# A change to a kernel

A Trainium2 kernel in raw Bass. Each change is traced through the code before it is run; then its result is given, and at the end why.

## The inputs

From the reference program:

~~~python
kernel_name = 'mk_early_fusion_d1_tok_img768_r4_1eea0d'
~~~

The reference program's inputs, by name, type and shape:

~~~text
x: float32 [16, 3, 128, 128]
txt: float32 [16, 32, 192]
L0_tok_patch_w: float32 [192, 3, 16, 16]
L0_tok_patch_b: float32 [192]
L0_tok_ln_g: float32 [192]
L0_tok_ln_b: float32 [192]
L0_tok_qkv_w: float32 [192, 576]
L0_tok_qkv_b: float32 [576]
L0_tok_proj_w: float32 [192, 192]
L0_tok_proj_b: float32 [192]
L0_tok_ff1_w: float32 [192, 768]
L0_tok_ff1_b: float32 [768]
L0_tok_ff2_w: float32 [768, 192]
L0_tok_ff2_b: float32 [192]
L0_attn_ln1_g: float32 [192]
L0_attn_ln1_b: float32 [192]
L0_attn_in_proj_w: float32 [192, 768]
L0_attn_conv_w: float32 [384, 4]
L0_attn_conv_b: float32 [384]
L0_attn_out_proj_w: float32 [384, 192]
L0_attn_ln2_g: float32 [192]
L0_attn_ln2_b: float32 [192]
L0_attn_qkv_w: float32 [192, 576]
L0_attn_qkv_b: float32 [576]
L0_attn_attn_proj_w: float32 [192, 192]
L0_attn_attn_proj_b: float32 [192]
L0_attn_ln3_g: float32 [192]
L0_attn_ln3_b: float32 [192]
L0_attn_ffn1_w: float32 [192, 768]
L0_attn_ffn1_b: float32 [768]
L0_attn_ffn2_w: float32 [768, 192]
L0_attn_ffn2_b: float32 [192]
L0_ffn_qkv_w: float32 [192, 2304]
L0_ffn_qkv_b: float32 [2304]
L0_ffn_q_norm_w: float32 [64]
L0_ffn_q_norm_b: float32 [64]
L0_ffn_k_norm_w: float32 [64]
L0_ffn_k_norm_b: float32 [64]
L0_ffn_wg_w: float32 [192, 10]
L0_ffn_wg0_w: float32 [192, 2]
L0_ffn_wg1_w: float32 [192, 2]
L0_ffn_proj_w: float32 [768, 192]
L0_ffn_proj_b: float32 [192]
~~~

## The kernel

This version passes the check below. Parts that the changes do not touch are left out, as marked.

~~~python
from collections import namedtuple
from contextlib import ExitStack
import numpy as np
import concourse.bass as bass
from concourse import mybir
F32 = mybir.dt.float32
ACT = mybir.ActivationFunctionType
ALU = mybir.AluOpType
AX = mybir.AxisListType
I32 = mybir.dt.int32
B, CH, IMG, P = 16, 3, 128, 16
D, F, NH = 192, 768, 12
NI, NT = (IMG // P) ** 2, 32
N = NI + NT
GS = 4
NG = B // GS
HC = 96
TA, TB = GS * NI, GS * N
# ... lines 19 to 34 left out
STEPS_TEXT = """
    d_en:0 d_em:0 d_x0:0=7 warm.0=3 a_bc=5 a_en:1 d_f1.0:0=2 a_em:1=5 d_f2.0:0=1 d_h2.0:0 a_tb=5 a_x0:1=0 d_qk:0=3
    a_f1.0:1=5 d_e.0:0 d_s.0:0 d_v:0=4 a_f2.0:1 d_s.1:0=5 d_pt.0:0=1 a_h2.0:1=4 d_o.0:0=3 d_e.1:0 d_pt.1:0=1 a_qk:1
    d_ot.0:0 a_wc.0 d_o.1:0=3 d_ot.1:0=3 a_e.0:1 d_pr:0 a_s.0:1=1 d_f1.1:0=4 a_e.1:1 a_wc.1 a_s.1:1=0 d_f2.1:0
    d_h2.1:0 a_pt.0:1 d_ht:0=0 a_v:1 a_o.0:1 a_pt.1:1 d_u:0=0 a_wc.2 a_ot.0:1=7 a_o.1:1=3 d_in.0:0 a_pb a_ot.1:1
    d_cv.0:0 d_cv.1:0 a_pr:1 d_in.1:0=2 d_cv.2:0 d_gt.0:0 a_f1.1:1 d_gt.1:0 d_gt.2:0 d_out.0:0=4 d_out.1:0
    d_out.2:0=1 a_f2.1:1=3 a_h2.1:1=5 b_u.1:0 a_ht:1=2 b_qk:0 a_u:1 b_v:0=2 b_e.0:0 b_s.0:0 warm.1=3 b_s.1:0 b_e.1:0
    b_n.0:0 b_n.1:0 a_in.0:1 b_pt.0:0=4 b_s.2:0 b_o.0:0=5 b_e.2:0 b_pt.1:0=3 b_e.3:0 a_cv.0:1 b_n.2:0 b_s.3:0=1
    a_cv.1:1 b_o.1:0 b_pt.2:0 b_n.3:0 a_in.1:1 b_o.2:0 b_pt.3:0=4 a_cv.2:1 b_pr.0:0=0 a_gt.0:1 b_pr.1:0=3 a_gt.1:1
    b_o.3:0=1 a_gt.2:1 b_pr.2:0=2 a_out.0:1 b_u.2:0 a_out.1:1=1 b_f1.0:0=5 b_f1.1:0=0 a_wc.3 a_out.2:1=3 b_f2.0:0
    b_f2.1:0 b_f2.2:0=2 warm.2=7 c_u:0=3 b_u.1:1=0 c_g:0=6 a_en:2 b_qk:1 a_em:2 b_s.0:1 b_v:1 a_x0:2 b_e.0:1
    b_s.1:1=5 b_e.1:1 b_n.0:1 a_f1.0:2 b_pt.0:1 b_n.1:1 a_f2.0:2=7 b_s.2:1 b_e.2:1 b_o.0:1 a_h2.0:2=7 b_n.2:1
    b_pt.1:1=2 a_qk:2=0 b_s.3:1 b_o.1:1 b_pr.0:1=0 b_e.3:1 b_pt.2:1=2 a_s.0:2 a_e.0:2 b_o.2:1 b_n.3:1 a_v:2=0
    a_pt.0:2=2 a_s.1:2=5 b_pt.3:1=2 a_o.0:2=7 a_e.1:2 b_pr.1:1 a_pt.1:2 b_o.3:1=7 a_ot.0:2 a_o.1:2 c_qk.0:0=3
    a_ot.1:2=6 c_qk.1:0 a_pr:2 b_pr.2:1=6 c_qt.0:0 c_qk.2:0 c_qt.1:0 c_v.0:0 a_f1.1:2 c_s.0:0 a_f2.1:2 b_u.2:1
    c_s.1:0 c_n.0:0 c_e.0:0 c_e.1:0 b_f1.0:1 c_n.1:0 b_f1.1:1=2 a_h2.1:2 b_f2.0:1 c_pt.0:0 a_ht:2 b_f2.1:1=1
    b_f2.2:1 c_v.1:0=5 c_qt.2:0 a_u:2=6 c_o.0:0 c_pt.1:0 c_s.2:0=5 c_e.2:0 c_s.3:0 c_v.2:0 c_e.3:0 c_n.2:0 a_in.0:2
    a_in.1:2=0 c_o.1:0 a_cv.0:2 c_v.3:0 c_n.3:0 c_pt.2:0=1 a_gt.0:2 a_cv.1:2 c_pr.0:0=0 c_o.2:0=3 c_pt.3:0=0
    a_cv.2:2 a_gt.1:2 c_pr.1:0=5 c_o.3:0 a_gt.2:2 a_out.0:2 a_out.1:2 a_out.2:2 c_pr.2:0 c_u:1=3 b_u.1:2=0 c_g:1=6
    a_en:3 b_qk:2 a_em:3 b_s.0:2 b_v:2 a_x0:3 b_e.0:2 b_s.1:2=5 b_e.1:2 b_n.0:2 a_f1.0:3 b_pt.0:2 b_n.1:2 a_f2.0:3=7
    b_s.2:2 b_e.2:2 b_o.0:2 a_h2.0:3=7 b_n.2:2 b_pt.1:2=2 a_qk:3=0 b_s.3:2 b_o.1:2 b_pr.0:2=0 b_e.3:2 b_pt.2:2=2
    a_s.0:3 a_e.0:3 b_o.2:2 b_n.3:2 a_v:3=0 a_pt.0:3=2 a_s.1:3=5 b_pt.3:2=2 a_o.0:3=7 a_e.1:3 b_pr.1:2 a_pt.1:3
    b_o.3:2=7 a_ot.0:3 a_o.1:3 c_qk.0:1=3 a_ot.1:3=6 c_qk.1:1 a_pr:3 b_pr.2:2=6 c_qt.0:1 c_qk.2:1 c_qt.1:1 c_v.0:1
    a_f1.1:3 c_s.0:1 a_f2.1:3 b_u.2:2 c_s.1:1 c_n.0:1 c_e.0:1 c_e.1:1 b_f1.0:2 c_n.1:1 b_f1.1:2=2 a_h2.1:3 b_f2.0:2
    c_pt.0:1 a_ht:3 b_f2.1:2=1 b_f2.2:2 c_v.1:1=5 c_qt.2:1 a_u:3=6 c_o.0:1 c_pt.1:1 c_s.2:1=5 c_e.2:1 c_s.3:1
    c_v.2:1 c_e.3:1 c_n.2:1 a_in.0:3 a_in.1:3=0 c_o.1:1 a_cv.0:3 c_v.3:1 c_n.3:1 c_pt.2:1=1 a_gt.0:3 a_cv.1:3
    c_pr.0:1=0 c_o.2:1=3 c_pt.3:1=0 a_cv.2:3 a_gt.1:3 c_pr.1:1=5 c_o.3:1 a_gt.2:3 a_out.0:3 a_out.1:3 a_out.2:3
    c_pr.2:1 b_u.1:3=2 b_qk:3=4 warm.3 b_s.0:3=2 b_s.1:3 b_n.0:3 b_e.0:3 b_e.1:3 e_u:2=1 b_v:3 b_pt.0:3 b_n.1:3
    b_s.2:3=1 b_o.0:3=7 b_pt.1:3 b_s.3:3=4 b_e.2:3 b_e.3:3 b_n.2:3 b_n.3:3 e_qk.0:2 b_o.1:3=5 e_v.0:2 b_pt.2:3=0
    b_pr.0:3 b_o.2:3 b_pt.3:3=1 b_pr.1:3=4 b_o.3:3 b_pr.2:3=5 e_qt.0:2 e_g:2=3 b_u.2:3=6 e_qk.1:2=0 e_qk.2:2
    b_f1.0:3 b_f1.1:3=5 e_qt.1:2 e_s.0:2 e_s.1:2 e_n.0:2 e_e.0:2 b_f2.0:3 e_e.1:2 b_f2.1:3 e_qt.2:2=3 e_v.1:2=0
    e_n.1:2 e_pt.0:2 e_s.2:2 e_o.0:2=2 e_v.2:2 e_pt.1:2=2 e_e.2:2 e_s.3:2=5 e_n.2:2 e_o.1:2=0 e_e.3:2 e_v.3:2
    e_pr.0:2 e_n.3:2 e_pt.2:2=1 b_f2.2:3 e_o.2:2=0 e_pt.3:2 e_pr.1:2 e_o.3:2 e_pr.2:2=3 c_u:3 c_g:3=7 c_qk.0:3
    c_qk.1:3=3 c_qk.2:3 c_v.0:3=3 c_qt.0:3=5 c_qt.1:3=2 c_s.0:3=5 c_e.0:3 c_s.1:3 c_e.1:3 c_n.0:3 c_v.1:3=6 c_n.1:3
    c_qt.2:3 c_pt.0:3 c_s.2:3 c_o.0:3=6 c_n.2:3 c_pt.1:3 c_e.2:3 c_v.2:3=6 c_s.3:3 c_o.1:3=6 c_v.3:3=0 c_pr.0:3
    c_e.3:3 c_pt.2:3=4 c_o.2:3 c_pt.3:3 c_n.3:3 c_pr.1:3 c_o.3:3 c_pr.2:3=6
# ... lines 71 to 75 left out
        word, _, group = word.partition(":")
        name, _, k = word.partition(".")
        order.append((name, int(k or 0), int(group or 0)))
        if bank:
            placed[order[-1]] = int(bank)
    return order, placed
ORDER, PLACED = units(STEPS_TEXT)
PSUM_BANKS = 8
BANKS = {"a_em": 1, "a_x0": 1, "a_f1": 3, "a_f2": 1, "a_h2": 1, "a_qk": 2, "a_v": 1, "a_s": 2, "a_pt": 2,
         "a_o": 1, "a_ot": 1, "a_pr": 1, "a_ht": 3, "a_u": 2, "a_in": 3, "a_out": 1, "b_u": 2, "c_u": 2, "b_qk": 3, "b_v": 2, "a_pb": 1, "a_tb": 1, "a_bc": 1, "heat": 1,
         "b_s": 3, "b_pt": 3, "b_o": 1, "b_pr": 1, "b_f1": 3, "b_f2": 1, "c_g": 1, "c_qk": 3, "c_qt": 3,
         "c_v": 2, "c_s": 3, "c_pt": 3, "c_o": 2, "c_pr": 1, "warm": 1}
READ_BY = {
    "a_em": lambda k: [("a_emb", 1)], "a_x0": lambda k: [("x0T", 2)], "a_f1": lambda k: [("a_h", 6 * k + 6)],
    "a_h2": lambda k: [("hT", 3) if k else ("x1T", 3)],
    "a_f2": lambda k: [("hT", 1) if k else ("x1T", 1)], "a_qk": lambda k: [("a_qkT", 4)],
    "a_v": lambda k: [("a_vB", 1)], "a_s": lambda k: [("a_sub", 2 * k + 2)], "a_pt": lambda k: [("a_pT", k + 1)],
    "a_o": lambda k: [("a_on", 2 * k + 2)], "a_ot": lambda k: [("a_oT", k + 1)], "a_pr": lambda k: [("x2T", 1)],
    "a_ht": lambda k: [("h_tm", 1)], "a_u": lambda k: [("x_lnT", 2)], "b_u": lambda k: [("lnT", 2 * k)],
    "c_u": lambda k: [("c_T", 2)],
    "a_in": lambda k: [("in_rows", k + 1)], "a_out": lambda k: [("x1_tm", k + 1)],
    "b_qk": lambda k: [("b_qT", 2), ("b_kB", 4)], "a_pb": lambda k: [("proj_b", 1)], "a_tb": lambda k: [("tproj_b", 1)], "a_bc": lambda k: [("bias_cols", 1)],
    "heat": lambda k: [], "b_v": lambda k: [("b_vB", 1)],
    "b_s": lambda k: [("b_sub", 2 * k + 2)], "b_pt": lambda k: [("b_pT", k + 1)], "b_o": lambda k: [("b_oT", k + 1)],
    "b_pr": lambda k: [("x2_tm", k + 1)], "b_f1": lambda k: [("b_h", k + 1)],
    "b_f2": lambda k: [("h2_tm", k + 1)], "c_g": lambda k: [("g_step", 4)], "c_qk": lambda k: [("qk_raw", k + 1)],
    "c_qt": lambda k: [("c_qkT", k + 1)], "c_v": lambda k: [("c_v", k + 1)], "c_s": lambda k: [("c_sub", 2 * k + 2)],
    "c_pt": lambda k: [("c_pT", k + 1)], "c_o": lambda k: [("c_oT", k + 1)],
    "c_pr": lambda k: [("out_tm", k + 1)], "warm": lambda k: [],
}
ONCE = ("a_bc", "a_tb", "a_pb", "a_wc")
TWIN = {"d": "a", "e": "c"}
TWIN_NAME = {"d": "early_", "e": "late_"}
def plain(name):
    return TWIN.get(name[0], name[0]) + name[1:]
for twin, chain in TWIN.items():
# ... lines 112 to 117 stand in the diff
        here, used = {}, dict.fromkeys(range(PSUM_BANKS), -1)
        for n, unit in enumerate(ORDER):
            if unit[0] not in BANKS:
                continue
            wide = BANKS[unit[0]]
            free = min(range(PSUM_BANKS - wide + 1), key=lambda b: max(used[b + x] for x in range(wide)))
            first = self.bank[unit] = PLACED.get(unit, free)
            taken = range(first, first + wide)
            self.over[unit] = sorted({here[b] for b in taken if b in here})
            for b in taken:
                here[b], used[b] = unit, n
PLACES = PsumPlaces()
PER_A = {
    "x_in": 16, "txt_in": 48, "a_emb": 1, "a_moments": 4, "a_root": POWER_STEPS, "a_xn": 2, "x0T": 2,
    "a_h": 12, "x1T": 3, "a_qkT": 4, "a_kB": 4, "a_vB": 1, "a_sub": 4, "a_exp": 2, "a_pT": 2,
    "a_on": 4, "a_oT": 2, "x2T": 1, "hT": 3,
    "h_tm": 1, "x_stats": 12, "x_root": 2 * POWER_STEPS + 1, "x_u": 6, "y_tm": 3, "x_lnT": 2,
    "in_rows": 2, "conv": 12, "conv_act": 3, "gate": 3, "x1_tm": 3, "pad": 1,
}
PER_B = {
    "ln_stats": 12, "ln_root": 2 * POWER_STEPS, "ln_u": 6, "lnT": 4,
    "b_qT": 2, "b_kB": 4, "b_mid": 4, "proj_b": 1, "tproj_b": 1, "bias_cols": 1,
    "b_vB": 1, "b_sub": 8, "b_exp": 4, "b_pT": 4, "b_w": 12, "b_oT": 4, "x2_tm": 3,
    "hx": 2, "b_h": 2, "h2_tm": 3,
}
PER_C = {
    "c_T": 2, "h2b": 1, "g_step": 23, "g_exp": 1, "gates": 2, "sq": 3, "qk_raw": 3, "ss": 3, "qk_root": 3 * ROOT_STEPS,
    "qkn": 3,
    "c_qkT": 3, "c_v": 4, "c_mid": 4, "c_sub": 8, "c_exp": 4, "c_pT": 4, "c_w": 16, "c_oT": 4, "out_tm": 3, "out_dma": 16,
}
def filled(name):
    return "filled_" + name
for name_ in BANKS:
    if name_ not in ("warm", "heat") and name_[0] not in TWIN:
        of_chain = PER_A if name_[0] == "a" and name_ not in ONCE else PER_C if name_[0] == "c" else PER_B
        of_chain[filled(name_)] = len({unit[1] for unit in ORDER if unit[0] == name_})
PER_GROUP = {**PER_A, **PER_B, **PER_C, **{"early_" + n_: k for n_, k in PER_A.items()},
             **{"late_" + n_: k for n_, k in PER_C.items()}}
TO_SP = (filled("a_em"), filled("a_ht"))
LATEST = ("x1_tm", "x_u", "x_stats", "x_root", filled("a_out"))
SHARED = {**{n_: "early_" + early for n_, early in zip(PER_C, [n_ for n_ in PER_A if n_ not in TO_SP])},
          **{"late_" + n_: before for n_, before in zip(PER_C, [n_ for n_ in PER_A if n_ not in LATEST])}}
def base(name):
    if name not in SHARED:
        return 0
    before = SHARED[name]
    return PER_GROUP[before] * (1 if before.startswith("early_") else NG - 1)
def done_before(chain, group):
    return {"a": group - 1, "b": group, "c": min(group, NG - 2), "d": 0, "e": 0}[chain]
XSide = namedtuple("XSide", "x_in a_emb a_bn a_mv a_root x0T x2T a_h a_kB x1T a_qT a_kT a_p a_pT a_vB a_max a_rec a_on a_oT h_tm "
                            "xr u xpad cv sz bn mv root")
YSide = namedtuple("YSide", "cT c_qT c_kT c_v pr pT c_oT out_rows gates")
def program(nc, xT, txtT, patchT, ident, peT, mask, prio, vec96, vec128, patch_b, tok_ff1, tok_ff2, tok_qkv, tok_proj,
            in_proj, out_proj, qkv, attn_proj, ffn1, ffn2, ffn2_b, cqkv, cproj, cproj_b, cgate, out):
    ctx = ExitStack()
    with ctx:
# ... lines 174 to 226 left out
        n_vB = GS * NH // 2 * 2 * (HD + 1)
# ... lines 228 to 235 left out
        a_vB, = cut(side_wide, (GS, NH // 2, 2 * (HD + 1)), at=F // 128 * TA)
# ... lines 237 to 241 left out
        hT, = cut(side_hT, (2, GS, N))
# ... lines 243 to 256 left out
        n0, n1 = DI // 128 * GS * (N + KC - 1), DI // 128 * TB
        xpad = attn[:, 0:n0].rearrange("p (c s t) -> p c s t", c=DI // 128, s=GS)
        cv = attn[:, n0:n0 + n1].rearrange("p (c s t) -> p c s t", c=DI // 128, s=GS)
# ... lines 260 to 264 left out
        heads = sb("heads", [128, 4 * TB + GS * NH * 2 * HD])
        b_qT = heads[:, 0:2 * TB].rearrange("p (c t) -> p c t", c=2)
        b_oT = heads[0:HC + 1, 2 * TB:4 * TB].rearrange("p (c t) -> p c t", c=2)
        b_vB = heads[0:N, 4 * TB:].rearrange("p (s h d) -> p s h d", s=GS, h=NH)
# ... lines 269 to 273 left out
        pr = sb("pr", [N, 2, NH * N])
# ... lines 275 to 277 left out
        rec = sb("rec", [N, 2, NH])
        gr = sb("gr", [N, 2, NH])
# ... lines 280 to 287 left out
        gsm = sb("gsm", [N, 12, GS, EXPERTS + 4])
        gates = sb("gates", [N, GS, 2, NH // 2])
# ... lines 290 to 293 left out
        y_main = YSide(cT, c_qT, c_kT, c_v, pr, pT, c_oT, out_rows, gates)
        e_x1T, e_qT, e_kT, e_p = cut(squares, (2, TA), (2, TA), (2, TA), (2, NH * NI))
        e_emb, = cut(squares, (TILES_A, D), at=6 * TA)
        e_xpad, e_cv, e_h_tm = cut(squares, (DI // 128, GS, N + KC - 1), (DI // 128, GS, N), (TILES_B, D))
# ... lines 298 to 302 left out
        e_vB, e_on = cut(side_c, (GS, NH // 2, 2 * (HD + 1)), (D,))
# ... lines 304 to 307 left out
        l_gates, = cut(e_small, (GS, 2, NH // 2), rows=N, at=TILES_A * 10 + 4 * NH + 12 * TILES_B)
# ... lines 309 to 322 left out
        S = {}
        for name in PER_GROUP:
# ... lines 325 to 340 left out
        class Where:
            def __init__(self, chain, group, first=False):
                self.chain, self.group, self.first = chain, group, first
                ahead = {"a": 2, "d": 2, "b": 1, "c": 0, "e": 0}[chain]
                self.a = done_before("d" if chain == "d" else "a", min(group + 2 - ahead, NG))
                self.b = min(group + 1 - ahead, NG - 1) if chain != "d" else 0
                self.c = done_before(chain, group) if ahead == 0 else group - ahead
                self.S = {name: S[self.own(name)] for name in S}
                self.x = x_early if chain == "d" or (chain == "b" and group == 0) else x_main
                self.y = y_late if chain == "e" else y_main
            def unit(self, unit):
                if unit[0] in ONCE or unit[0] in ("warm", "heat"):
                    return (*unit, 0)
                return (self.chain + unit[0][1:], unit[1], self.group)
            def own(self, name):
                twins = {"d": PER_A, "e": PER_C}.get(self.chain, {})
                return TWIN_NAME[self.chain] + name if name in twins else name
            def upto(self, name, group, k=None):
                return upto(self.own(name), group, k)
            def count(self, unit):
                if unit[0] in ONCE:
                    return 0
                return {"a": self.a, "b": self.b, "c": self.c}[unit[0][0]]
        def upto(name, group, k=None):
            return base(name) + group * PER_GROUP[name] + (PER_GROUP[name] if k is None else k)
# ... lines 366 to 370 left out
        def reads_before(w, unit, *own):
            most = {w.own(name): upto(w.own(name), w.count(unit), k) for name, k in own}
# ... lines 373 to 377 left out
        def fill_count(w, unit):
            return w.upto(filled(unit[0]), w.count(unit), unit[1] + 1 - FIRST_K.get(unit[0], 0))
        def fill_sem(w, unit):
            return w.S[filled(unit[0])]
        def run(eng, steps):
            views, seen_warm = {}, False
            for name, k, group in ORDER:
                if plain(name) not in steps:
                    continue
                single = name in ONCE or name in ("warm", "heat")
                chain, of = ("a", 1) if single else (name[0], group)
                first = (chain, of) in (("d", 0), ("a", 1), ("b", 0), ("c", 0))
                if name == "warm":
                    first, seen_warm = not seen_warm, True
                if (chain, of, first) not in views:
                    views[chain, of, first] = Where(chain, of, first)
                steps[plain(name)](views[chain, of, first], k)
# ... lines 395 to 422 left out
        def text(eng, group, done):
            for rows, part, src_rows, src_part in ((slice(0, HC), 0, slice(0, HC), 0),
                                                   (slice(HC, 128), 0, slice(0, 128 - HC), 1),
                                                   (slice(0, 64), 1, slice(128 - HC, HC), 1)):
                eng.dma_start(hT[rows, part, :, NI:N], txtT[group, src_rows, src_part]).then_inc(done, 16)
# ... lines 428 to 430 left out
        def _(sp):
# ... lines 432 to 451 left out
            sp.dma_start(last_row[:, :], cqkv[HC - 1:HC, 1, :].to_broadcast([128, 3 * NH * HD2]))\
# ... lines 453 to 460 left out
            sp.dma_start(last_gate[:, :], cgate[HC - 1:HC, 1, :].to_broadcast([128, EXPERTS + 4]))\
# ... lines 462 to 470 left out
            def a_ht(w, _):
                if w.chain == "d":
                    return
                if w.group == 1:
                    sp.wait_ge(S["early_" + filled("a_ht")], upto("early_" + filled("a_ht"), 0))
                else:
                    sp.wait_ge(w.S[filled("a_ht")], w.upto(filled("a_ht"), w.a - 1))
                text(sp, w.group, w.S["txt_in"])
            run(sp, {"a_em": a_em, "a_ht": a_ht})
# ... lines 480 to 482 left out
        def _(pe):
# ... lines 484 to 531 left out
            def a_em(w, _):
# ... lines 533 to 536 left out
                for tile in range(TILES_A):
                    for j in range(KP):
                        if w.chain == "d" and tile == 0 and j % 2 == 0:
# ... lines 540 to 603 left out
            def a_v(w, _):
# ... lines 605 to 611 left out
                for kc in range(2):
                    for s in range(GS):
                        tokens = slice(s * NI, (s + 1) * NI)
                        for odd in range(2):
                            rows = slice(64 * odd, 64 * odd + 64)
                            r = rows if kc else slice(0, 128)
                            m = pe.matmul(t[rows, s * HC:(s + 1) * HC], w.x.x1T[r, kc, tokens], wv[r, kc, odd],
                                          start=(kc == 0 and s == 0), stop=(kc == 1 and s == GS - 1))
                m.then_inc(fill_sem(w, ("a_v", 0)), 1)
            def a_s(w, t2):
                for sem_read, value in reads_before(w, ("a_s", t2)):
                    pe.wait_ge(sem_read, value)
                t = slot(w, ("a_s", t2)).rearrange("p b n -> p (b n)")
# ... lines 625 to 632 left out
                m.then_inc(fill_sem(w, ("a_s", t2)), 1)
# ... lines 634 to 675 left out
            def a_ht(w, _):
                for sem_read, value in reads_before(w, ("a_ht", 0)):
                    pe.wait_ge(sem_read, value)
                t = slot(w, ("a_ht", 0))
# ... lines 680 to 685 left out
                m.then_inc(fill_sem(w, ("a_ht", 0)), 1)
# ... lines 687 to 708 left out
            def c_u(w, _):
                for sem_read, value in reads_before(w, ("c_u", 0)):
                    pe.wait_ge(sem_read, value)
                t = slot(w, ("c_u", 0))
# ... lines 713 to 715 left out
                m.then_inc(fill_sem(w, ("c_u", 0)), 1)
# ... lines 717 to 735 left out
            def a_out(w, tile):
                for sem_read, value in reads_before(w, ("a_out", tile)):
# ... lines 738 to 741 left out
                tm_product(w, ("a_out", tile), w.x.cv.rearrange("p c s t -> p c (s t)"), w_out, DI // 128)
# ... lines 743 to 751 left out
            def b_v(w, _):
# ... lines 753 to 758 left out
                split_product([t[0:N, s % 2, s // 2 * D:(s // 2 + 1) * D] for s in range(GS)],
# ... lines 760 to 778 left out
            def turn_p(w, unit, s):
                t = slot(w, unit)
                for h in range(NH):
                    m = pe.transpose(t[0:N, h // 4, (h % 4) * N:(h % 4 + 1) * N], w.y.pr[:, s % 2, h * N:(h + 1) * N],
# ... lines 783 to 801 left out
            def b_pr(w, tile):
                for sem_read, value in reads_before(w, ("b_pr", tile), ("b_oT", samples_of(tile))):
                    pe.wait_ge(sem_read, value)
                t = slot(w, ("b_pr", tile))
# ... lines 806 to 809 left out
                chunks(t[:, 0:D], lambda kc, k: b_oT[0:k, kc, tile * 128:(tile + 1) * 128],
                       lambda kc, k: w_proj[0:k, kc, :], fill_sem(w, ("b_pr", tile)))
# ... lines 812 to 821 left out
            def b_f2(w, tile):
                for sem_read, value in reads_before(w, ("b_f2", tile)):
# ... lines 824 to 827 left out
                tm_product(w, ("b_f2", tile), b_h, w_ff2, F // 128, halves="b_h")
            def c_g(w, _):
# ... lines 830 to 835 left out
                split_product([t[0:N, s * k14:(s + 1) * k14] for s in range(GS)],
                              lambda s, kc, r: w.y.cT[r, kc, s * N:(s + 1) * N],
                              lambda s, kc, r: w_cgate[r, kc, :], fill_sem(w, ("c_g", 0)), (0,) * GS, [0] * GS)
# ... lines 839 to 885 left out
            def c_o(w, s):
                for sem_read, value in reads_before(w, ("c_o", s), ("c_pT", s + 1), ("c_v", min(s + 2, GS))):
# ... lines 888 to 911 left out
            run(pe, {"warm": warm, "heat": heat, "a_bc": a_bc, "a_em": a_em, "a_x0": a_x0, "a_f1": a_f1, "a_h2": a_h2, "a_tb": a_tb,
                          "a_f2": a_f2, "a_qk": a_qk, "a_v": a_v, "a_s": a_s,
                          "a_pt": a_pt, "a_o": a_o, "a_ot": a_ot, "a_pr": a_pr, "a_ht": a_ht, "a_u": a_u,
                          "b_u": b_u, "c_u": c_u, "a_in": a_in, "a_out": a_out, "b_qk": b_qk, "a_pb": a_pb, "b_v": b_v, "b_s": b_s, "b_pt": b_pt, "b_o": b_o,
                          "b_pr": b_pr, "b_f1": b_f1, "b_f2": b_f2, "c_g": c_g, "c_qk": c_qk,
# ... lines 917 to 919 left out
        def _(act):
# ... lines 921 to 952 left out
            def a_v(w, _):
                act.wait_ge(fill_sem(w, ("a_v", 0)), fill_count(w, ("a_v", 0)))
                t = slot(w, ("a_v", 0))
                for odd in range(2):
                    r = slice(64 * odd, 64 * odd + 64)
                    src = t[r, 0:GS * HC].rearrange("p (s n d) -> p s n d", s=GS, d=HD)
# ... lines 959 to 974 left out
            def a_ht(w, _):
                act.wait_ge(fill_sem(w, ("a_ht", 0)), fill_count(w, ("a_ht", 0)))
                t = slot(w, ("a_ht", 0))
# ... lines 978 to 992 left out
            def c_u(w, _):
                act.wait_ge(fill_sem(w, ("c_u", 0)), fill_count(w, ("c_u", 0)))
                act.activation(w.y.cT[:, 0, :], slot(w, ("c_u", 0))[:, 0, 0:TB], ACT.Copy).then_inc(w.S["c_T"], 1)
            def a_in(w, j):
                act.wait_ge(fill_sem(w, ("a_in", j)), fill_count(w, ("a_in", j)))
                t = slot(w, ("a_in", j))
                if j == 0:
                    for c in range(3):
                        m = act.activation(w.x.xpad[:, c, :, KC - 1:], t[:, c, 0:TB].rearrange("p (s t) -> p s t", s=GS),
# ... lines 1002 to 1031 left out
            def numerators(w, stage, s, head):
                act.wait_ge(w.S[stage + "_sub"], w.upto(stage + "_sub", w.count(stage), 2 * s + 2))
                act.activation(w.y.pr[:, s % 2, :], w.y.pr[:, s % 2, :], ACT.Exp, scale=head ** -0.5)\
                   .then_inc(w.S[stage + "_exp"], 1)
            def turned(w, stage, s):
                act.wait_ge(fill_sem(w, (stage + "_pt", s)), fill_count(w, (stage + "_pt", s)))
                t = slot(w, (stage + "_pt", s))
                act.activation(w.y.pT[:, :, :].rearrange("p (b h) t -> p b (h t)", b=3), t[0:N, :, 0:4 * N], ACT.Copy)\
                   .then_inc(w.S[stage + "_pT"], 1)
# ... lines 1041 to 1054 left out
            def c_qk(w, tile):
# ... lines 1056 to 1059 left out
                if tile == 1 and w.chain == "c" and w.group < 2:
# ... lines 1061 to 1095 left out
            run(act, {"c_pr": c_pr, "a_f1": a_f1, "a_qk": a_qk, "a_v": a_v, "a_e": a_e, "a_pt": a_pt,
                           "a_ot": a_ot, "a_ht": a_ht, "a_u": a_u, "b_u": b_u, "c_u": c_u, "a_in": a_in, "a_cv": a_cv, "b_qk": b_qk, "b_v": b_v,
# ... lines 1098 to 1103 left out
        def _(dve):
# ... lines 1105 to 1120 left out
            def powered(w, name, group, done, starts):
                for start in starts:
                    start().then_inc(w.S[name], 1)
                dve.wait_ge(w.S[name], w.upto(name, group, done + len(starts) + 1))
            def inverse_root(w, tile, n, name, group, done, start):
                x, y, t = (tile[:, r, 0:n] for r in range(3))
                count = [done]
                def ordered(ins):
                    ins.then_inc(w.S[name], 1)
                    count[0] += 1
                    dve.wait_ge(w.S[name], w.upto(name, group, count[0]))
                ordered(start())
                ordered(dve.tensor_scalar(y.bitcast(I32), x.bitcast(I32), 1, None, ALU.logical_shift_right))
                ordered(dve.tensor_scalar(y.bitcast(I32), y.bitcast(I32), -1.0, float(ROOT_SEED), ALU.mult, ALU.add))
                ordered(dve.tensor_tensor(t, y, y, ALU.mult))
                ordered(dve.scalar_tensor_tensor(out=t, in0=t, scalar=-0.5, in1=x, op0=ALU.mult, op1=ALU.mult))
                ordered(dve.scalar_tensor_tensor(out=y, in0=t, scalar=1.5, in1=y, op0=ALU.add, op1=ALU.mult))
                ordered(dve.tensor_tensor(t, y, y, ALU.mult))
                ordered(dve.tensor_tensor(t, t, x, ALU.mult))
                ordered(dve.scalar_tensor_tensor(out=t, in0=t, scalar=-10.0 / 3.0, in1=t, op0=ALU.add, op1=ALU.mult))
                ordered(dve.scalar_tensor_tensor(out=y, in0=t, scalar=5.0, in1=y, op0=ALU.add, op1=ALU.mult))
            def a_en(w, _):
                dve.wait_ge(fill_sem(w, ("a_em", 0)), fill_count(w, ("a_em", 0)))
                t = slot(w, ("a_em", 0))
                pb = w_patch_b[:, :].unsqueeze(1).to_broadcast([128, TILES_A, D])
# ... lines 1146 to 1158 left out
                for n in range(TILES_A):
                    dve.tensor_scalar(w.x.a_emb[:, n, :], w.x.a_emb[:, n, :], w.x.a_mv[:, n, 0:1], w.x.a_root[:, 1, n:n + 1],
                                      ALU.subtract, ALU.mult).then_inc(w.S["a_xn"], 1)
            def a_x0(w, _):
                dve.wait_ge(fill_sem(w, ("a_x0", 0)), fill_count(w, ("a_x0", 0)))
                t = slot(w, ("a_x0", 0)).rearrange("p (c s t) -> p c s t", c=2, s=GS)
                for c in range(2):
                    pe_c = w_pe[:, c, :].unsqueeze(1).to_broadcast([128, GS, NI])
                    m = dve.scalar_tensor_tensor(out=w.x.x0T[:, c, :].rearrange("p (s t) -> p s t", s=GS),
                                                 in0=t[:, c], scalar=split_col("tok_g", c), in1=pe_c, op0=ALU.mult,
                                                 op1=ALU.add).then_inc(w.S["x0T"], 1)
            def by_sample(ap):
                return ap.rearrange("p (s t) -> p s t", s=GS)
# ... lines 1172 to 1196 left out
            def a_s(w, t2):
                dve.wait_ge(fill_sem(w, ("a_s", t2)), fill_count(w, ("a_s", t2)))
                t = slot(w, ("a_s", t2)).rearrange("p b n -> p (b n)")[:, 0:NH * NI].rearrange("p (h k) -> p h k", k=NI)
                dve.tensor_reduce(w.x.a_max[:, t2, :], t, AX.X, ALU.max).then_inc(w.S["a_sub"], 1)
                dve.wait_ge(w.S["a_sub"], w.upto("a_sub", w.a, 2 * t2 + 1))
                mb = w.x.a_max[:, t2, :].unsqueeze(2).to_broadcast([128, NH, NI])
                dve.tensor_tensor(w.x.a_p[:, t2, :].rearrange("p (h k) -> p h k", k=NI), t, mb, ALU.subtract)\
                   .then_inc(w.S["a_sub"], 1)
            def a_o(w, t2):
# ... lines 1206 to 1209 left out
                dve.tensor_tensor(w.x.a_on[:, :].rearrange("p (h d) -> p h d", h=NH), t[:, :, 0:HD],
                                  w.x.a_rec[:, t2, :].unsqueeze(2).to_broadcast([128, NH, HD]), ALU.mult)\
# ... lines 1212 to 1227 left out
            def variance_after(w):
                return dve.tensor_scalar(w.x.root["x_root"][:, 0, TILES_B:2 * TILES_B], w.x.mv["x_mv"][:, :, 1], 1.0 + EPS,
                                         EPS * EPS, ALU.mult, ALU.add)
            def normalise(w, name, dst, src, mean, scale):
                for tile in range(TILES_B):
                    dve.tensor_scalar(dst[:, tile, :], src[:, tile, :], mean[:, tile, 0:1], scale[:, tile:tile + 1],
                                      ALU.subtract, ALU.mult).then_inc(w.S[name], 1)
            def a_ht(w, _):
                dve.wait_ge(fill_sem(w, ("a_ht", 0)), fill_count(w, ("a_ht", 0)))
                t = slot(w, ("a_ht", 0))
# ... lines 1238 to 1246 left out
            def a_u(w, _):
                dve.wait_ge(fill_sem(w, ("a_u", 0)), fill_count(w, ("a_u", 0)))
                t = slot(w, ("a_u", 0))
                dve.tensor_scalar(xlT[:, 1, :], t[:, 1, 0:TB], split_col("ln1_g", 1), split_col("ln1_b", 1),
                                  ALU.mult, ALU.add).then_inc(w.S["x_lnT"], 1)
            def b_u(w, n):
                dve.wait_ge(fill_sem(w, ("b_u", n)), fill_count(w, ("b_u", n)))
                t = slot(w, ("b_u", n))
                dve.tensor_scalar(bT[:, 1, :], t[:, 1, 0:TB], split_col(f"ln{n + 1}_g", 1),
                                  split_col(f"ln{n + 1}_b", 1), ALU.mult, ALU.add).then_inc(w.S["lnT"], 1)
            def c_u(w, _):
                dve.wait_ge(fill_sem(w, ("c_u", 0)), fill_count(w, ("c_u", 0)))
                dve.tensor_scalar(w.y.cT[:, 1, :], slot(w, ("c_u", 0))[:, 1, 0:TB], ones_row[:, 1:2], ones_row[:, 0:1],
                                  ALU.mult, ALU.add).then_inc(w.S["c_T"], 1)
# ... lines 1261 to 1264 left out
            def a_cv(w, c):
# ... lines 1266 to 1269 left out
                for n in range(KC):
                    tap = KC - 1 - n
                    src = w.x.xpad[:, c, :, tap:tap + N]
                    if n == 0:
                        m = dve.tensor_scalar(w.x.cv[:, c], src, col128("conv_w", c * KC + tap), col128("conv_b", c),
                                              ALU.mult, ALU.add)
                    else:
                        dve.wait_ge(w.S["conv"], w.upto("conv", w.a, c * KC + n))
                        m = dve.scalar_tensor_tensor(out=w.x.cv[:, c], in0=src, scalar=col128("conv_w", c * KC + tap),
                                                     in1=w.x.cv[:, c], op0=ALU.mult, op1=ALU.add)
                    m.then_inc(w.S["conv"], 1)
            def a_gt(w, c):
                dve.wait_ge(w.S["in_rows"], w.upto("in_rows", w.a))
                dve.wait_ge(w.S["conv_act"], w.upto("conv_act", w.a, c + 1))
                dve.tensor_tensor(w.x.cv[:, c], w.x.cv[:, c], w.x.sz[:, c, :].rearrange("p (s t) -> p s t", s=GS), ALU.mult)\
                   .then_inc(w.S["gate"], 1)
            def residual(w, unit, name, x):
                dve.wait_ge(fill_sem(w, unit), fill_count(w, unit))
                t = slot(w, unit)
                tile = unit[1]
                dve.tensor_tensor(x[:, tile, :], t[:, 0:D], x[:, tile, :], ALU.add).then_inc(w.S[name], 1)
                dve.wait_ge(w.S[name], w.upto(name, w.count(unit), tile + 1))
            def a_out(w, tile):
                dve.wait_ge(w.S["y_tm"], w.upto("y_tm", w.a, tile + 1))
                residual(w, ("a_out", tile), "x1_tm", w.x.xr)
                statistics(w, "x_stats", w.x.xr[:, tile, :], tile)
                if tile == TILES_B - 1:
                    moments(w, "x_stats", "x_mv", w.a, 1)
                    powered(w, "x_root", w.a, POWER_STEPS + 1, [lambda: variance(w, "x_mv", "x_root")])
                    normalise(w, "x_u", w.x.u, w.x.xr, w.x.mv["x_mv"], w.x.root["x_root"][:, 1, 0:TILES_B])
            def sum_and_norm(w, unit, name, x, n):
                residual(w, unit, name, x)
                statistics(w, "ln_stats", x[:, unit[1], :], unit[1])
                if unit[1] == TILES_B - 1:
                    moments(w, "ln_stats", "ln_mv", w.b, n)
                    powered(w, "ln_root", w.b, n * POWER_STEPS, [lambda: variance(w, "ln_mv", "ln_root")])
                    normalise(w, "ln_u", u2, x, w.x.mv["ln_mv"], w.x.root["ln_root"][:, 1, 0:TILES_B])
            def less_max(w, stage, s):
                dve.wait_ge(fill_sem(w, (stage + "_s", s)), fill_count(w, (stage + "_s", s)))
                t = slot(w, (stage + "_s", s))[0:N, :, 0:4 * N].rearrange("p b (h k) -> p b h k", k=N)
                mx = smax[:, s % 2, :].rearrange("p (b h) -> p b h", b=3)
                dve.tensor_reduce(mx, t, AX.X, ALU.max).then_inc(w.S[stage + "_sub"], 1)
                dve.wait_ge(w.S[stage + "_sub"], w.upto(stage + "_sub", w.count(stage), 2 * s + 1))
                dve.tensor_tensor(w.y.pr[:, s % 2, :].rearrange("p (b h k) -> p b h k", b=3, k=N), t,
                                  mx.unsqueeze(3).to_broadcast([N, 3, 4, N]), ALU.subtract)\
                   .then_inc(w.S[stage + "_sub"], 1)
            def weights(w, stage, s):
# ... lines 1317 to 1322 stand in the diff
                dve.wait_ge(w.S[done], w.upto(done, w.count(stage), steps * s + 2))
                factor = rec
                if stage == "c":
                    dve.wait_ge(w.S["gates"], w.upto("gates", w.count(stage)))
                    dve.tensor_tensor(gr[:, s % 2, :], rec[:, s % 2, :],
                                      w.y.gates[:, s].rearrange("p o n -> p (o n)"), ALU.mult)\
# ... lines 1329 to 1336 stand in the diff
                dve.wait_ge(w.S["hx"], w.upto("hx", w.b))
                sum_and_norm(w, ("b_f2", tile), "h2_tm", hx, 1)
            def c_g(w, _):
                dve.wait_ge(fill_sem(w, ("c_g", 0)), fill_count(w, ("c_g", 0)))
                t = slot(w, ("c_g", 0))[0:N, 0:GS * (EXPERTS + 4)].rearrange("p (s k) -> p s k", s=GS)
                step = [0]
                def ordered(ins):
                    ins.then_inc(w.S["g_step"], 1)
                    step[0] += 1
                    dve.wait_ge(w.S["g_step"], w.upto("g_step", w.c, step[0]))
                def rows(n, lo, hi):
                    return gsm[:, n, :, lo:hi]
                def spread(ap, k):
                    return ap.to_broadcast([N, GS, k])
                pairs = lambda n, at: gsm[:, n, :, at:at + 4].rearrange("p s (a b) -> p s a b", b=2)
                E_ = EXPERTS
                mx = rows(0, 0, 1)
                mx2 = gsm[:, 0, :, 1:3]
                ordered(dve.tensor_reduce(gsm[:, 0, :, 0], t[:, :, 0:E_], AX.X, ALU.max))
                ordered(dve.tensor_reduce(mx2, t[:, :, E_:E_ + 4].rearrange("p s (a b) -> p s a b", b=2), AX.X, ALU.max))
                ordered(dve.tensor_tensor(rows(1, 0, E_), t[:, :, 0:E_], spread(mx, E_), ALU.subtract))
                m = dve.tensor_tensor(pairs(1, E_), t[:, :, E_:E_ + 4].rearrange("p s (a b) -> p s a b", b=2),
                                      mx2.unsqueeze(3).to_broadcast([N, GS, 2, 2]), ALU.subtract)
                ordered(m)
                dve.wait_ge(w.S["g_exp"], w.upto("g_exp", w.c))
                e = rows(1, 0, E_)
                prio_b = w_prio[:, :].unsqueeze(1).to_broadcast([N, GS, E_])
                def first_of_largest(values, n):
                    top = gsm[:, n, :, 0:1]
                    ordered(dve.tensor_reduce(gsm[:, n, :, 0], values, AX.X, ALU.max))
                    ordered(dve.tensor_tensor(rows(n + 1, 0, E_), values, spread(top, E_), ALU.is_equal))
                    ordered(dve.tensor_tensor(rows(n + 1, 0, E_), rows(n + 1, 0, E_), prio_b, ALU.mult))
                    ordered(dve.tensor_reduce(gsm[:, n, :, 1], rows(n + 1, 0, E_), AX.X, ALU.max))
                    ordered(dve.tensor_tensor(rows(n + 2, 0, E_), rows(n + 1, 0, E_), spread(gsm[:, n, :, 1:2], E_),
                                              ALU.is_equal))
                first_of_largest(e, 2)
                ordered(dve.scalar_tensor_tensor(out=rows(5, 0, E_), in0=rows(4, 0, E_), scalar=-2.0, in1=e,
                                                 op0=ALU.mult, op1=ALU.add))
                first_of_largest(rows(5, 0, E_), 6)
                ordered(dve.tensor_tensor(rows(9, 0, E_), rows(4, 0, E_), rows(8, 0, E_), ALU.add))
                ordered(dve.tensor_tensor(rows(9, 0, E_), rows(9, 0, E_), e, ALU.mult))
# ... lines 1378 to 1380 left out
                ordered(dve.tensor_tensor(gsm[:, 10, :, 4:6], rows(1, E_, E_ + 2), spread(gsm[:, 11, :, 1:2], 2),
                                          ALU.mult))
                ordered(dve.scalar_tensor_tensor(out=gsm[:, 10, :, 6], in0=gsm[:, 10, :, 4], scalar=4.0,
                                                 in1=gsm[:, 11, :, 2], op0=ALU.mult, op1=ALU.mult))
                ordered(dve.scalar_tensor_tensor(out=gsm[:, 10, :, 7], in0=gsm[:, 10, :, 5], scalar=4.0,
                                                 in1=gsm[:, 11, :, 0], op0=ALU.mult, op1=ALU.mult))
                dve.tensor_tensor(w.y.gates[:, :, :, 0], rows(1, E_ + 2, E_ + 4), spread(gsm[:, 10, :, 6:7], 2), ALU.mult)\
                   .then_inc(w.S["gates"], 1)
                dve.tensor_tensor(w.y.gates[:, :, :, 1:], rows(9, 0, E_).rearrange("p s (n two) -> p s two n", two=2),
                                  gsm[:, 10, :, 7:8].unsqueeze(3).to_broadcast([N, GS, 2, E_ // 2]), ALU.mult)\
                   .then_inc(w.S["gates"], 1)
                assert step[0] == PER_GROUP["g_step"], step[0]
            def c_qk(w, tile):
# ... lines 1394 to 1397 left out
                inverse_root(w, qk_root, 2 * NH, "qk_root", w.c, tile * ROOT_STEPS,
                             lambda: dve.tensor_scalar(qk_root[:, 0, :], ss[:, :], ROOT_SCALE / HD2, ROOT_SCALE * EPS,
                                                       ALU.mult, ALU.add))
                dve.wait_ge(w.S["qk_raw"], w.upto("qk_raw", w.c, tile + 1))
                qk = qkn[tile % 2].rearrange("p (h d) -> p h d", d=HD2)
                dve.tensor_tensor(qk, qk, qk_root[:, 1, :].unsqueeze(2).to_broadcast([128, 2 * NH, HD2]), ALU.mult)\
# ... lines 1404 to 1407 left out
            def a_wc(w, part):
                dve.wait_ge(loads["cqkv"], 16 * n_loads["cqkv"])
                if part == 0:
# ... lines 1411 to 1416 left out
                    dve.tensor_scalar(ones_row[:, 1:2], ones_row[:, 0:1], -1.0, 1.0, ALU.mult, ALU.add)\
# ... lines 1418 to 1422 left out
                    for c, rows in ((0, 128), (1, 64)):
                        m = dve.tensor_tensor(k_bias[0:rows, :, c], w_parity[0:rows, :],
                                              bias_col("k", c, rows).to_broadcast([rows, 2]), ALU.mult)
                    m.then_inc(s_less, 1)
                    dve.tensor_tensor(w_cgate[:, :, :], w_cgate[:, :, :],
                                      last_gate[:, :].unsqueeze(1).to_broadcast([128, 2, EXPERTS + 4]), ALU.subtract)\
                       .then_inc(s_less, 1)
                    dve.tensor_tensor(w_cqkv[:, 0, :], w_cqkv[:, 0, :], last_row[:, :], ALU.subtract).then_inc(s_less, 1)
                elif part == 1:
                    dve.wait_ge(s_ones, 2)
                    dve.tensor_scalar(last_row[:, :], last_row[:, :], ones_row[:, 1:2], None, ALU.mult)\
# ... lines 1434 to 1438 left out
                else:
# ... lines 1440 to 1444 left out
                    dve.scalar_tensor_tensor(out=wv, in0=w_mean[:, kc, :].unsqueeze(2).to_broadcast([128, 2 * NH, HD2]),
                                             scalar=-1.0 / HD2, in1=wv, op0=ALU.mult, op1=ALU.add)\
# ... lines 1447 to 1465 left out
            run(dve, {"a_en": a_en, "a_x0": a_x0, "a_f2": a_f2, "a_h2": a_h2, "a_s": a_s, "a_o": a_o,
                           "a_pr": a_pr, "a_ht": a_ht, "a_u": a_u, "b_u": b_u, "c_u": c_u, "a_in": a_in, "a_cv": a_cv,
                           "a_gt": a_gt, "a_out": a_out, "b_s": lambda w, s: less_max(w, "b", s), "b_n": lambda w, s: weights(w, "b", s),
                           "b_pr": b_pr, "b_f2": b_f2,
                           "c_g": c_g, "c_qk": c_qk, "c_s": lambda w, s: less_max(w, "c", s),
                           "c_n": lambda w, s: weights(w, "c", s),
# ... lines 1472 to 1474 left out
        def _(pool):
# ... lines 1476 to 1484 left out
            def a_en(w, _):
                power(w, w.x.a_root, TILES_A, "a_root", w.a, 1)
            def a_ht(w, _):
                power(w, w.x.root["x_root"], 2 * TILES_B, "x_root", w.a, 2)
            def a_out(w, tile):
                if tile == TILES_B - 1:
                    power(w, w.x.root["x_root"], TILES_B, "x_root", w.a, POWER_STEPS + 2)
            def b_f2(w, tile):
                if tile == TILES_B - 1:
                    power(w, w.x.root["ln_root"], TILES_B, "ln_root", w.b, POWER_STEPS + 1)
            def a_s(w, t2):
                if w.first:
                    pool.wait_ge(loads["tables"], 16 * n_loads["tables"])
                if t2 == 1:
                    pool.wait_ge(fill_sem(w, ("a_s", 0)), fill_count(w, ("a_s", 0)))
                else:
                    pool.wait_ge(w.S["a_qkT"], w.upto("a_qkT", w.a, 2))
                for c, (rows, heads_of) in enumerate(A_PARTS):
                    shape = [rows, heads_of.stop - heads_of.start, 128]
                    pool.tensor_tensor(w.x.a_kB[0:rows, heads_of, :],
                                       w.x.a_kT[0:rows, c, t2 * 128:(t2 + 1) * 128].unsqueeze(1).to_broadcast(shape),
                                       w_mask[0:rows, 0:shape[1]].unsqueeze(2).to_broadcast(shape), ALU.mult)\
                        .then_inc(w.S["a_kB"], 1)
            def b_pr(w, tile):
                if tile < TILES_B - 1:
                    return
                power(w, w.x.root["ln_root"], TILES_B, "ln_root", w.b, 1)
                pool.wait_ge(w.S["ln_u"], w.upto("ln_u", w.b, TILES_B))
                if 0 < w.group < 3:
                    pool.wait_ge(w.S["h2b"], w.upto("h2b", w.c))
                elif w.group == 3:
                    pool.wait_ge(S["late_h2b"], upto("late_h2b", 0))
                bias = w_ff2_b[:, :].unsqueeze(1).to_broadcast([128, TILES_B, D])
                pool.tensor_tensor(hx[:, :, :], w.x.xr[:, :, :], w.x.h_tm[:, :, :], ALU.add).then_inc(w.S["hx"], 1)
                pool.wait_ge(w.S["hx"], w.upto("hx", w.b, 1))
                pool.tensor_tensor(hx[:, :, :], hx[:, :, :], bias, ALU.add).then_inc(w.S["hx"], 1)
            def c_u(w, _):
                pool.wait_ge(w.S["ln_u"], w.upto("ln_u", w.group))
                if w.chain == "e":
                    pool.wait_ge(fill_sem(w, ("c_u", 0)), fill_count(w, ("c_u", 0)))
                elif w.c > 0:
# ... lines 1526 to 1532 stand in the diff
    ang = pos / np.power(np.float32(10000.0), np.float32(2.0) * i / np.float32(D))
    pe = np.zeros((NI, D), np.float32)
    pe[:, 0::2] = np.sin(ang)
    pe[:, 1::2] = np.cos(ang)
    return pe
def chunked(a, rows):
    return np.ascontiguousarray(a.reshape(-1, rows, a.shape[-1]).transpose(1, 0, 2))
def with_bias(a, b):
    row = np.stack([b, np.zeros_like(b)])[None]
    return np.ascontiguousarray(np.concatenate([chunked(a, HC), row], axis=0))
def kernel(**inputs):
    import concourse.bacc as _bacc
    from concourse.bass_utils import run_bass_kernel_spmd as _run
    v = {k: np.asarray(a) for k, a in inputs.items()}
    tok, att, ffn = (lambda n: v["L0_tok_" + n]), (lambda n: v["L0_attn_" + n]), (lambda n: v["L0_ffn_" + n])
    per96 = lambda b: b.reshape(2, HC).T
    rows = lambda b: np.ascontiguousarray(np.broadcast_to(b, (128, D)))
    pix = v["x"].reshape(NG, GS, CH, IMG // P, P, IMG // P, P).transpose(0, 2, 4, 6, 1, 3, 5)
    arrays = {
        "xT": pix.reshape(NG, KP, 128, TA).transpose(0, 2, 1, 3),
        "txtT": v["txt"].reshape(NG, GS, NT, 2, HC).transpose(0, 4, 3, 1, 2),
        "patchT": chunked(tok("patch_w").reshape(D, -1).T, 128),
        "ident": np.eye(128, dtype=np.float32),
        "peT": positions().T.reshape(2, HC, NI).transpose(1, 0, 2),
        "mask": (np.arange(HC)[:, None] // HD == np.arange(6)[None]).astype(np.float32),
        "prio": np.broadcast_to(np.arange(EXPERTS, 0, -1).astype(np.float32), (N, EXPERTS)),
        "vec96": np.concatenate([per96(tok("ln_g")), per96(tok("ff2_b"))] +
                                [per96(att(f"ln{n}_{k}")) for n in (1, 2, 3) for k in "gb"] +
                                [per96(tok("ln_b"))], axis=1),
        "vec128": np.concatenate([att("conv_w").reshape(3, 128, KC).transpose(1, 0, 2).reshape(128, 3 * KC),
                                  att("conv_b").reshape(3, 128).T] +
                                 [np.concatenate([ffn(n), ffn(n)])[:, None] for n in
                                  ("q_norm_w", "q_norm_b", "k_norm_w", "k_norm_b")], axis=1),
        "patch_b": rows(tok("patch_b")),
        "tok_ff1": with_bias(tok("ff1_w"), tok("ff1_b")),
        "tok_ff2": chunked(tok("ff2_w"), 128),
        "tok_qkv": with_bias(tok("qkv_w"), tok("qkv_b")),
# ... lines 1570 to 1590 left out
~~~

## The check

Each version is built for the chip and then run in the instruction-level simulator with its race detector on. The run must end, and the outputs must be finite and agree with the reference within bounds. A version can fail by a data race, a semaphore race, a deadlock, NaN or inf, wrong values, a read of memory that it has not written, or a refusal by the build. The simulator fills memory that was never written with NaN and refuses most reads of bytes that still belong to an earlier tile.

## Change 1, to the kernel above

~~~diff
--- before.py
+++ after.py
@@ -112,6 +112,7 @@
     for name_ in [n_ for n_ in BANKS if n_.startswith(chain + "_") and n_ not in ONCE]:
         BANKS[twin + name_[1:]] = BANKS[name_]
         READ_BY[twin + name_[1:]] = (lambda k, of=READ_BY[name_], twin=twin: [(TWIN_NAME[twin] + n_, v) for n_, v in of(k)])
+BY_GPSIMD = {(chain, group, s) for chain, group in (("b", 0), ("c", 3)) for s in (1, 3)}
 class PsumPlaces:
     def __init__(self):
         self.bank, self.over = {}, {}
@@ -1317,6 +1318,8 @@
                 done, steps = stage + "_w", PER_GROUP[stage + "_w"] // GS
                 e = w.y.pr[:, s % 2, :].rearrange("p (h k) -> p h k", k=N)
                 dve.wait_ge(w.S[stage + "_exp"], w.upto(stage + "_exp", w.count(stage), s + 1))
+                if (w.chain, w.group, s - 1) in BY_GPSIMD:
+                    dve.wait_ge(w.S[done], w.upto(done, w.count(stage), steps * s))
                 dve.tensor_reduce(psum[:, s % 2, :], e, AX.X, ALU.add).then_inc(w.S[done], 1)
                 dve.wait_ge(w.S[done], w.upto(done, w.count(stage), steps * s + 1))
                 dve.reciprocal(rec[:, s % 2, :], psum[:, s % 2, :]).then_inc(w.S[done], 1)
@@ -1329,8 +1332,9 @@
                        .then_inc(w.S[done], 1)
                     dve.wait_ge(w.S[done], w.upto(done, w.count(stage), steps * s + 3))
                     factor = gr
-                dve.tensor_tensor(e, e, factor[:, s % 2, :].unsqueeze(2).to_broadcast([N, NH, N]), ALU.mult)\
-                   .then_inc(w.S[done], 1)
+                if (w.chain, w.group, s) not in BY_GPSIMD:
+                    dve.tensor_tensor(e, e, factor[:, s % 2, :].unsqueeze(2).to_broadcast([N, NH, N]), ALU.mult)\
+                       .then_inc(w.S[done], 1)
             def b_pr(w, tile):
                 sum_and_norm(w, ("b_pr", tile), "x2_tm", w.x.xr, 0)
             def b_f2(w, tile):
@@ -1526,7 +1530,16 @@
                     pool.wait_ge(w.S["out_dma"], w.upto("out_dma", w.c - 1))
                 bias = w_cproj_b[:, :].unsqueeze(1).to_broadcast([128, TILES_B, D])
                 pool.tensor_tensor(w.y.out_rows[:, :, :], hx[:, :, :], bias, ALU.add).then_inc(w.S["h2b"], 1)
-            run(pool, {"a_en": a_en, "a_ht": a_ht, "a_out": a_out, "b_f2": b_f2, "a_s": a_s, "b_pr": b_pr, "c_u": c_u})
+            def weights(w, stage, s):
+                if (w.chain, w.group, s) not in BY_GPSIMD:
+                    return
+                done, steps = stage + "_w", PER_GROUP[stage + "_w"] // GS
+                e = w.y.pr[:, s % 2, :].rearrange("p (h k) -> p h k", k=N)
+                factor = gr if stage == "c" else rec
+                pool.wait_ge(w.S[done], w.upto(done, w.count(stage), steps * s + steps - 1))
+                pool.tensor_tensor(e, e, factor[:, s % 2, :].unsqueeze(2).to_broadcast([N, NH, N]), ALU.mult)\
+                    .then_inc(w.S[done], 1)
+            run(pool, {"b_n": lambda w, s: weights(w, "b", s), "c_n": lambda w, s: weights(w, "c", s), "a_en": a_en, "a_ht": a_ht, "a_out": a_out, "b_f2": b_f2, "a_s": a_s, "b_pr": b_pr, "c_u": c_u})
 def positions():
     pos = np.arange(NI, dtype=np.float32)[:, None]
     i = np.arange(D // 2, dtype=np.float32)[None, :]
~~~

### Trace

1. The diff, hunk by hunk.
   - Hunk 1 adds `BY_GPSIMD = {("b",0,1),("b",0,3),("c",3,1),("c",3,3)}`.
   - Hunk 2 adds, in DVE `weights`, a wait on the stage's `_w` semaphore at `steps * s` when `s - 1` is in the set, that is for s = 2 (s = 4 does not exist).
   - Hunk 3 skips the DVE final multiply of `e` (in `w.y.pr`) for units in the set.
   - Hunk 4 adds `weights` on GpSimd, which waits at `steps*s + steps - 1`, multiplies `e` by `rec` or `gr`, and increments `_w`. It is registered for `b_n` and `c_n`.

2. Counts. `PER_B["b_w"]` is 12, so `steps` = 3; `PER_C["c_w"]` is 16, so `steps` = 4. For b, s=1, DVE increments at reduce (4) and reciprocal (5), and the multiply makes 6. GpSimd waits for 3*1+3-1 = 5, then increments to 6. For c, s=1, the values are reduce 5, reciprocal 6, gates product 7, multiply 8; GpSimd waits for 4+3 = 7 and makes it 8. Totals per group stay 12 and 16, and the PE side's wait values keep their meaning.

3. Does `(w.chain, w.group, s)` match the intended units? In `run`, `views[chain, of, first] = Where(chain, of, first)` gives `w.chain` = "b", `w.group` = 0, and "c", 3. Chain "e" runs group 2 only, so it never matches. On GpSimd, `plain("e_n")` is `"c_n"`; the function returns at once. `w.count("b")` indexes `unit[0][0]` of the string "b", which is "b", giving `self.b`. For group 0, ahead is 1, so b = min(0, 3) = 0. For c group 3, `self.c = done_before("c", 3)` = min(3, 2) = 2; `c_w` base is given by `SHARED`, and `upto` adds it on both engines alike.

4. Can a semaphore race arise from two engines incrementing `b_w`? ORDER for b group 0: `b_s.0 b_s.1 b_n.0 b_n.1 b_s.2 b_n.2 b_s.3 b_n.3`.
   - After `b_n.1`, DVE increments to 5 and GpSimd makes 6.
   - The next DVE increment of `b_w` is the reduce of `b_n.2`, and the new wait `steps * s` = 6 stands before it, since (b,0,1) is in the set. So 7 cannot be reached before GpSimd has finished.
   - GpSimd's wait at 5 is met by DVE increments only: 4 is waited for by DVE before the reciprocal.
   - The value 3, by DVE's multiply of `b_n.0`, is followed by the reduce of `b_n.1` incrementing to 4 without a wait between; both are DVE, in-order, and that is as before. DVE's wait at 4 needs both.

5. After s = 3 in b group 0: GpSimd waits 11 and makes 12. The next group's `b_n.0:1` on DVE has s = 0, so `s - 1` = -1 and no new wait. Its reduce increments `b_w` to 13 and waits `upto(b_w, 1, 1)` = 13. Could DVE's increment come before GpSimd's 12? Any order must go through other semaphores. `b_n.0:1` first waits `b_exp` for group 1, which follows `b_sub` for group 1 sample 0. That follows `b_s.0:1` filled by PE. PE reached it after `b_pt.3:0` and `b_o.3:0` in ORDER. The PE's `b_pt.3:0` must have its input `pr` ready. The wait line of `turn_p`'s caller is omitted (783 to 801), but the transpose in `turn_p` reads `w.y.pr[:, s % 2, ...]` and must wait on `b_w` at 12 for sample 3. PE is in program order, so `b_s.0:1` fill comes after that wait. The chain closes provided that wait is `b_w` ≥ 12, which the totals of 12 per group suggest but the printed lines do not show.

6. For c group 3, s = 3: value 16 by GpSimd is the last of `c_w` in the program. The set's c group is the last one; nothing from DVE comes later. However `SHARED` reuses the semaphore of an early PER_A name for `c_w`. That chain is group 0 only and is finished long before. Chain e uses `late_c_w`, sharing with an a-chain semaphore, so it does not mix with `c_w`.

7. Data hazards on `pr`. For b_n.1, GpSimd reads and writes `pr[:,1]`. The next writer of `pr[:,1]`: `less_max` for s = 3 (`b_s.3`), DVE.
   - Before, DVE's own order placed the multiply of s = 1 earlier. `b_s.3` waits `fill_sem(b_s, 3)`. ORDER has `b_pt.1:0` before `b_s.3:0`, but what matters is PE's position: `b_n.1 b_pt.0 b_s.2 b_o.0 b_e.2 b_pt.1 b_e.3 b_n.2 b_s.3`. PE runs `b_pt.1` before `b_s.3`, and `b_pt.1` waits for the multiply. The fill of `b_s.3` is therefore later than the GpSimd write and than the PE read of `pr[:,1]`, which the kernel needed before too.
   - For c group 3: `c_n.1 c_qt.2 c_pt.0 c_s.2 c_o.0 c_n.2 c_pt.1 c_e.2 c_v.2 c_s.3`. `c_pt.1` precedes `c_s.3` on PE as well.
   - `b_s.1:1` of the next group rewrites `pr[:,1]`, behind `b_pt.3:0` on PE.

8. `rec[:,1]` and `gr[:,1]` are read by GpSimd; who rewrites them? The next writer is `weights` with s = 3, after s = 2's wait at 6 (or 8 for c). For group 0's s = 3, the next rewrite is b_n.1:1, behind step 5's chain. Between b and c groups `rec` is shared: after b group 0 come `c_n.*:0`, where `c_n.1:0` writes `rec[:,1]`. This lies behind `b_n.1:1` and later. `psum` is not read by GpSimd. For c group 3, the set reads `gr`, and no e or b unit follows `c_n.3:3`.

9. Does the x/y view alter `pr`? `y_main` and `y_late` are both built with fields; chain b and c use `y_main`, so both engines address the same `pr`. For chain e, the constructor is omitted, but no e unit is active after `c_u:3`.

10. GpSimd ordering: its wait at 5 covers the DVE reciprocal, and earlier increments cover `e` through DVE's wait on `b_exp`: DVE's reduce followed that wait and counts in `b_w`. So the ACT exp is ordered transitively. GpSimd's operands are SBUF; `pr` is `[N, 2, NH*N]` and starts at partition 0, like `rec` and `gr`. A `tensor_tensor` with broadcast is already used there. No PSUM is touched.

11. Deadlock? GpSimd is in order. In group 0: entries by ORDER on GpSimd near `b_n.1:0` include `d_*`, `a_ht:1`, then `b_n.1:0`, `b_n.3:0`, `b_pr.2:0`, `a_out.2:1`. Between the last two stand `a_out.0`/`a_out.1` with no work. `power` for `a_ht:1` waits on DVE work of the same unit in ORDER. `b_pr.2:0` follows `b_n.3:0`; all waits point backward in the common ORDER. DVE's wait at 6 in `b_n.2:0` needs GpSimd's `b_n.1:0`, earlier in ORDER, whose wait at 5 is earlier still. In c group 3, before `c_n.1:3` GpSimd has `c_u:3`, whose work on `hx` and `out_dma` belongs to earlier units. No cycle forms.

12. Does the reduce of `b_n.2` still order against `b_n.1`'s same-engine state? It writes `psum[:,0]`, disjoint. The multiply for s = 2 is on DVE with `rec[:,0]` after a wait at 8. That closes.

13. Weighing: counts, increment order and data order agree. The riskiest access is GpSimd's multiply of `pr[:,1]` for `("b",0,3)` against the next group's increments of `b_w`, closed through PE's in-order `b_pt.3:0` ahead of `b_s.0:1`, whose wait line is unprinted. Within a group `dve.wait_ge(w.S[done], w.upto(done, w.count(stage), steps * s))` closes it. The forecast is a pass.

Verdict before the run: it passes the check (chance of passing: 86 in 100).

### Result

The version passed the check.

## Why change 1 passed

A near version failed with a semaphore race:

~~~text
SemaphoreRace: PE (I-740) waits for semaphore $161 b_w >= 3, which can be met by DVE (I-4548) (incremented it to 1), DVE (I-4550) (incremented it to 2), Pool (I-6059) (incremented it to 3) and also by DVE (I-4548) (incremented it to 1), DVE (I-4550) (incremented it to 2), DVE (I-4553) (incremented it to 4): on hardware the wait may pass after either.
~~~

From that version to this one:

~~~diff
--- before.py
+++ after.py
@@ -113,5 +113,5 @@
         BANKS[twin + name_[1:]] = BANKS[name_]
         READ_BY[twin + name_[1:]] = (lambda k, of=READ_BY[name_], twin=twin: [(TWIN_NAME[twin] + n_, v) for n_, v in of(k)])
-BY_GPSIMD = {(chain, group, s) for chain, group in (("b", 0), ("c", 3)) for s in range(3)}
+BY_GPSIMD = {(chain, group, s) for chain, group in (("b", 0), ("c", 3)) for s in (1, 3)}
 class PsumPlaces:
     def __init__(self):
@@ -1319,4 +1319,6 @@
                 e = w.y.pr[:, s % 2, :].rearrange("p (h k) -> p h k", k=N)
                 dve.wait_ge(w.S[stage + "_exp"], w.upto(stage + "_exp", w.count(stage), s + 1))
+                if (w.chain, w.group, s - 1) in BY_GPSIMD:
+                    dve.wait_ge(w.S[done], w.upto(done, w.count(stage), steps * s))
                 dve.tensor_reduce(psum[:, s % 2, :], e, AX.X, ALU.add).then_inc(w.S[done], 1)
                 dve.wait_ge(w.S[done], w.upto(done, w.count(stage), steps * s + 1))
~~~

The weak point is two engines incrementing one counting semaphore. For `("b", 0, 1)`, DVE's reduce and reciprocal bring `b_w` to 4 and 5, and GpSimd's multiply must supply 6. The next DVE increment of `b_w` is the reduce of sample 2. The added `dve.wait_ge(w.S[done], w.upto(done, w.count(stage), steps * s))` holds it until 6, so 6 cannot be made up without GpSimd. In `("c", 3, 1)` the same line waits for 8 within the group.

The near version gave GpSimd samples 0, 1 and 2 and had no such wait. Its message shows the result: PE (I-740) waits for `b_w >= 3`, the third increment can be Pool (I-6059), but DVE (I-4553) may come first. With sample 0's multiply skipped, DVE's next increment of `b_w` in the printed code is the reduce of sample 1. PE could then transpose `pr` before the multiply. With `s in (1, 3)`, DVE does sample 0's multiply itself, ahead of that reduce in its own FIFO.

After sample 3 of b group 0 no new wait applies. The next `b_w` increment follows group 1's scores, which PE fills after `b_pt.3:0`. In c group 3 nothing increments `c_w` later. The rule, a wait that different increments can meet, comes from the message.

On a chip. No chip run of this version is shown, and a pass in the simulator leaves that open.

The trace in hindsight. The forecast was right. Step 4 decided it: DVE's added wait at `steps * s` = 6 stands before its next `b_w` increment. Step 5 closed the crossing into group 1, and step 6 the end of c group 3. One claim in step 11 is false: not all waits point backward in the common ORDER. `c_n.2:3` waits on `c_exp` for its sample but stands before `c_e.2:3`, and `b_n.0:3` stands before `b_e.0:3`. The new GpSimd wait and DVE's new wait do point backward or to the same unit. The `c_w` values in steps 2, 6 and 8 are counts within a group; the shared base and two earlier c groups add to both sides alike.

Steps 5, 7 and 13 rested on the left-out PE wait in `turn_p`'s callers. The near message, with PE waiting for `b_w >= 3`, shows that wait exists for sample 0, and the pass supports the value 12 for sample 3. The pass also settles, for the checker, step 11's reading that no cycle forms.

To carry over. When part of a unit's work moves to a second engine that increments the same semaphore, check that the first engine waits for that increment before its own next one, or that another chain orders them. Check this at every sample boundary and at the crossing into the next group.
